# Reordering of the Vector engine's step in the second layer's expert stage: norm statistics interleaved with the combine and final norm of finished rows

A Trainium2 kernel in raw Bass, reviewed for correctness before it was run.

## The reference

~~~python
import numpy as np
import jax
import jax.numpy as jnp
def _softmax(x, axis=-1):
    return jax.nn.softmax(x, axis=axis)
def _gelu(x):
    return jax.nn.gelu(x, approximate=True)
def _silu(x):
    return jax.nn.silu(x)
def _sigmoid(x):
    return jax.nn.sigmoid(x)
def _layernorm(x, axis=-1, eps=1e-05):
    m = jnp.mean(x, axis=axis, keepdims=True)
    v = jnp.var(x, axis=axis, keepdims=True)
    return (x - m) / jnp.sqrt(v + eps)
def _scatter_add(tgt, idx, src, axis=0):
    return tgt.at[idx].add(src)
def _segment_sum(src, seg, n):
    return jax.ops.segment_sum(src, seg, n)
kernel_name = 'mk_flamingo_gated_d2_seqx_r4_b9a48d'
def setup_inputs(seed: int=0):
    np.random.seed(seed)
    _w = jnp.asarray
    def _rec_inputs():
        import jax
        import jax.numpy as jnp
        _rk = jax.random.key(seed)
        x = -0.0002928 + 1 * jax.random.normal(jax.random.fold_in(_rk, 1), (16, 112, 256), jnp.float32)
        _lenS = 112 - jax.random.randint(jax.random.fold_in(_rk, 7), (16,), 0, max(1, 112 // 4) + 1, jnp.int32)
        _lenS2 = 375 - jax.random.randint(jax.random.fold_in(_rk, 8), (16,), 0, max(1, 375 // 4) + 1, jnp.int32)
        _ctx_1024P = jax.random.normal(jax.random.fold_in(_rk, 11), (16, 16, 256), jnp.float32)
        _ctx_1024c = jax.random.dirichlet(jax.random.fold_in(_rk, 511), 0.3 * jnp.ones((16,), jnp.float32), (16, 375))
        _ctx_1024t = jnp.einsum('bsk,bkd->bsd', _ctx_1024c, _ctx_1024P)
        _ctx_1024t = _ctx_1024t * jax.lax.rsqrt(jnp.mean(jnp.square(_ctx_1024t)) + 1e-12) * 0.953939
        ctx_1024 = -1.39393e-06 + 0.999914 * (_ctx_1024t + 0.3 * jax.random.normal(jax.random.fold_in(_rk, 611), (16, 375, 256), jnp.float32))
        _g = jax.random.normal(jax.random.fold_in(_rk, 9001), (2, 2), jnp.float32)
        _g = jnp.sign(_g) * jnp.maximum(jnp.abs(_g), 1.0) + (_g == 0) * 1.0
        g_xattn = _g[0]
        g_ffn = _g[1]
        return (x, ctx_1024, g_xattn, g_ffn)
    x, ctx_1024, g_xattn, g_ffn = _rec_inputs()
    def _L0_xattn_setup():
        import jax, jax.numpy as jnp
        import numpy as np
        HIDDEN = 256
        NUM_HEADS = 16
        HEAD_DIM = HIDDEN // NUM_HEADS
        key = jax.random.key(seed)
        ks = jax.random.split(key, 10)
        B, T, S = (2, 512, 512)
        sc = 1.0 / np.sqrt(HIDDEN)
        inp = {'tgt': jax.random.normal(ks[0], (B, T, HIDDEN), jnp.float32), 'src': jax.random.normal(ks[1], (B, S, HIDDEN), jnp.float32), 'Wq': jax.random.normal(ks[2], (NUM_HEADS, HIDDEN, HEAD_DIM), jnp.float32) * sc, 'bq': jnp.zeros((NUM_HEADS, HEAD_DIM), jnp.float32), 'Wk': jax.random.normal(ks[3], (NUM_HEADS, HIDDEN, HEAD_DIM), jnp.float32) * sc, 'bk': jnp.zeros((NUM_HEADS, HEAD_DIM), jnp.float32), 'Wv': jax.random.normal(ks[4], (NUM_HEADS, HIDDEN, HEAD_DIM), jnp.float32) * sc, 'bv': jnp.zeros((NUM_HEADS, HEAD_DIM), jnp.float32), 'Wo': jax.random.normal(ks[5], (HIDDEN, HIDDEN), jnp.float32) * sc, 'bo': jnp.zeros((HIDDEN,), jnp.float32)}
        return inp
    _L0_xattn_all = _L0_xattn_setup()
    _L0_xattn_in = {k: v for k, v in _L0_xattn_all.items() if k in ('Wq', 'bq', 'Wk', 'bk', 'Wv', 'bv', 'Wo', 'bo')}
    del _L0_xattn_all
    def _L0_ffn_setup():
        import jax, jax.numpy as jnp
        import numpy as np
        D_MODEL = 256
        HIDDEN = 512
        E_ROUTED = 14
        E_SHARED = 2
        TOP_K = 2
        EPS = 1e-09
        RMS_EPS = 1.1920929e-07
        def _ffn(xn, rw, W1, W2):
            ms = jnp.mean(xn * xn, axis=-1, keepdims=True)
            h = xn * jax.lax.rsqrt(ms + RMS_EPS) * rw
            return jax.nn.silu(h @ W1) @ W2
        key = jax.random.key(seed)
        ks = jax.random.split(key, 9)
        B, T = (2, 256)
        x = jax.random.normal(ks[0], (B, T, D_MODEL), dtype=jnp.float32)
        router_w = jax.random.normal(ks[1], (D_MODEL, E_ROUTED), dtype=jnp.float32) * 0.006
        rms_w = jnp.ones((E_ROUTED, D_MODEL), dtype=jnp.float32)
        w1 = jax.random.normal(ks[2], (E_ROUTED, D_MODEL, HIDDEN), dtype=jnp.float32) * 0.02
        w2 = jax.random.normal(ks[3], (E_ROUTED, HIDDEN, D_MODEL), dtype=jnp.float32) * 0.02
        rms_w_s = jnp.ones((E_SHARED, D_MODEL), dtype=jnp.float32)
        w1_s = jax.random.normal(ks[4], (E_SHARED, D_MODEL, HIDDEN), dtype=jnp.float32) * 0.02
        w2_s = jax.random.normal(ks[5], (E_SHARED, HIDDEN, D_MODEL), dtype=jnp.float32) * 0.02
        return {'x': x, 'router_w': router_w, 'rms_w': rms_w, 'w1': w1, 'w2': w2, 'rms_w_s': rms_w_s, 'w1_s': w1_s, 'w2_s': w2_s}
    _L0_ffn_all = _L0_ffn_setup()
    _L0_ffn_in = {k: v for k, v in _L0_ffn_all.items() if k in ('router_w', 'rms_w', 'w1', 'w2', 'rms_w_s', 'w1_s', 'w2_s')}
    del _L0_ffn_all
    def _L1_xattn_setup():
        import jax, jax.numpy as jnp
        import numpy as np
        C = 256
        B, SQ, SKV = (4, 512, 512)
        key = jax.random.key(seed)
        ks = jax.random.split(key, 10)
        s = 1.0 / np.sqrt(C)
        return {'x': jax.random.normal(ks[0], (B, SQ, C), jnp.float32), 'content_embeddings': jax.random.normal(ks[1], (B, SKV, C), jnp.float32), 'Wq': jax.random.normal(ks[2], (C, C), jnp.float32) * s, 'bq': jnp.zeros((C,), jnp.float32), 'Wk': jax.random.normal(ks[3], (C, C), jnp.float32) * s, 'bk': jnp.zeros((C,), jnp.float32), 'Wv': jax.random.normal(ks[4], (C, C), jnp.float32) * s, 'bv': jnp.zeros((C,), jnp.float32), 'Wo': jax.random.normal(ks[5], (C, C), jnp.float32) * s, 'bo': jnp.zeros((C,), jnp.float32)}
    _L1_xattn_all = _L1_xattn_setup()
    _L1_xattn_in = {k: v for k, v in _L1_xattn_all.items() if k in ('Wq', 'bq', 'Wk', 'bk', 'Wv', 'bv', 'Wo', 'bo')}
    del _L1_xattn_all
    def _L1_ffn_setup():
        import jax, jax.numpy as jnp
        import numpy as np
        EPS_LN = 1e-05
        EPS_GATE = 1e-08
        def layer_norm(x, gamma, beta):
            mu = jnp.mean(x, axis=-1, keepdims=True)
            var = jnp.mean(jnp.square(x - mu), axis=-1, keepdims=True)
            return (x - mu) * jax.lax.rsqrt(var + EPS_LN) * gamma + beta
        key = jax.random.key(seed)
        ks = jax.random.split(key, 8)
        B, S, D, E, H = (4, 1024, 256, 4, 512)
        s_in = 1.0 / np.sqrt(D)
        s_h = 1.0 / np.sqrt(H)
        return {'h': jax.random.normal(ks[0], (B, S, D), dtype=jnp.float32), 'router_w': jax.random.uniform(ks[1], (E, D), jnp.float32, -s_in, s_in), 'rn_g': jnp.ones((D,), jnp.float32), 'rn_b': jnp.zeros((D,), jnp.float32), 'w1': jax.random.uniform(ks[2], (E, D, H), jnp.float32, -s_in, s_in), 'ln_g': jnp.ones((E, H), jnp.float32), 'ln_b': jnp.zeros((E, H), jnp.float32), 'w2': jax.random.uniform(ks[3], (E, H, D), jnp.float32, -s_h, s_h), 'on_g': jnp.ones((D,), jnp.float32), 'on_b': jnp.zeros((D,), jnp.float32)}
    _L1_ffn_all = _L1_ffn_setup()
    _L1_ffn_in = {k: v for k, v in _L1_ffn_all.items() if k in ('router_w', 'rn_g', 'rn_b', 'w1', 'ln_g', 'ln_b', 'w2', 'on_g', 'on_b')}
    del _L1_ffn_all
    return {'x': x, 'ctx_1024': ctx_1024, 'g_xattn': g_xattn, 'g_ffn': g_ffn, 'L0_xattn_Wq': _L0_xattn_in['Wq'], 'L0_xattn_bq': _L0_xattn_in['bq'], 'L0_xattn_Wk': _L0_xattn_in['Wk'], 'L0_xattn_bk': _L0_xattn_in['bk'], 'L0_xattn_Wv': _L0_xattn_in['Wv'], 'L0_xattn_bv': _L0_xattn_in['bv'], 'L0_xattn_Wo': _L0_xattn_in['Wo'], 'L0_xattn_bo': _L0_xattn_in['bo'], 'L0_ffn_router_w': _L0_ffn_in['router_w'], 'L0_ffn_rms_w': _L0_ffn_in['rms_w'], 'L0_ffn_w1': _L0_ffn_in['w1'], 'L0_ffn_w2': _L0_ffn_in['w2'], 'L0_ffn_rms_w_s': _L0_ffn_in['rms_w_s'], 'L0_ffn_w1_s': _L0_ffn_in['w1_s'], 'L0_ffn_w2_s': _L0_ffn_in['w2_s'], 'L1_xattn_Wq': _L1_xattn_in['Wq'], 'L1_xattn_bq': _L1_xattn_in['bq'], 'L1_xattn_Wk': _L1_xattn_in['Wk'], 'L1_xattn_bk': _L1_xattn_in['bk'], 'L1_xattn_Wv': _L1_xattn_in['Wv'], 'L1_xattn_bv': _L1_xattn_in['bv'], 'L1_xattn_Wo': _L1_xattn_in['Wo'], 'L1_xattn_bo': _L1_xattn_in['bo'], 'L1_ffn_router_w': _L1_ffn_in['router_w'], 'L1_ffn_rn_g': _L1_ffn_in['rn_g'], 'L1_ffn_rn_b': _L1_ffn_in['rn_b'], 'L1_ffn_w1': _L1_ffn_in['w1'], 'L1_ffn_ln_g': _L1_ffn_in['ln_g'], 'L1_ffn_ln_b': _L1_ffn_in['ln_b'], 'L1_ffn_w2': _L1_ffn_in['w2'], 'L1_ffn_on_g': _L1_ffn_in['on_g'], 'L1_ffn_on_b': _L1_ffn_in['on_b']}
def reference(x, ctx_1024, g_xattn, g_ffn, L0_xattn_Wq, L0_xattn_bq, L0_xattn_Wk, L0_xattn_bk, L0_xattn_Wv, L0_xattn_bv, L0_xattn_Wo, L0_xattn_bo, L0_ffn_router_w, L0_ffn_rms_w, L0_ffn_w1, L0_ffn_w2, L0_ffn_rms_w_s, L0_ffn_w1_s, L0_ffn_w2_s, L1_xattn_Wq, L1_xattn_bq, L1_xattn_Wk, L1_xattn_bk, L1_xattn_Wv, L1_xattn_bv, L1_xattn_Wo, L1_xattn_bo, L1_ffn_router_w, L1_ffn_rn_g, L1_ffn_rn_b, L1_ffn_w1, L1_ffn_ln_g, L1_ffn_ln_b, L1_ffn_w2, L1_ffn_on_g, L1_ffn_on_b):
    import jax
    import jax.numpy as jnp
    def _L0_xattn_ref(tgt, src, Wq, bq, Wk, bk, Wv, bv, Wo, bo):
        import jax, jax.numpy as jnp
        import numpy as np
        HIDDEN = 256
        NUM_HEADS = 16
        HEAD_DIM = HIDDEN // NUM_HEADS
        q = jnp.einsum('btd,hdk->bhtk', tgt, Wq) + bq[None, :, None, :]
        k = jnp.einsum('bsd,hdk->bhsk', src, Wk) + bk[None, :, None, :]
        v = jnp.einsum('bsd,hdk->bhsk', src, Wv) + bv[None, :, None, :]
        scale = 1.0 / jnp.sqrt(jnp.asarray(HEAD_DIM, q.dtype))
        scores = jnp.einsum('bhtk,bhsk->bhts', q, k) * scale
        weights = jax.nn.softmax(scores, axis=-1)
        out = jnp.einsum('bhts,bhsk->bhtk', weights, v)
        B, H, T, Dh = out.shape
        h = out.transpose(0, 2, 1, 3).reshape(B, T, H * Dh)
        return h @ Wo + bo
    def _L0_ffn_ref(x, router_w, rms_w, w1, w2, rms_w_s, w1_s, w2_s):
        import jax, jax.numpy as jnp
        import numpy as np
        D_MODEL = 256
        HIDDEN = 512
        E_ROUTED = 14
        E_SHARED = 2
        TOP_K = 2
        EPS = 1e-09
        RMS_EPS = 1.1920929e-07
        def _ffn(xn, rw, W1, W2):
            ms = jnp.mean(xn * xn, axis=-1, keepdims=True)
            h = xn * jax.lax.rsqrt(ms + RMS_EPS) * rw
            return jax.nn.silu(h @ W1) @ W2
        B, T, D = x.shape
        N = B * T
        xf = x.reshape(N, D)
        gates = jax.nn.softmax(xf @ router_w, axis=-1)
        top_v, top_i = jax.lax.top_k(gates, TOP_K)
        masked = jnp.zeros_like(gates).at[jnp.arange(N)[:, None], top_i].set(top_v)
        masked = masked / (masked.sum(axis=-1, keepdims=True) + EPS)
        routed = jax.vmap(lambda rw_, W1_, W2_: _ffn(xf, rw_, W1_, W2_))(rms_w, w1, w2)
        routed_out = jnp.einsum('end,ne->nd', routed, masked)
        shared = jax.vmap(lambda rw_, W1_, W2_: _ffn(xf, rw_, W1_, W2_))(rms_w_s, w1_s, w2_s).sum(0)
        return (routed_out + shared).reshape(B, T, D)
    def _L1_xattn_ref(x, content_embeddings, Wq, bq, Wk, bk, Wv, bv, Wo, bo):
        import jax, jax.numpy as jnp
        import numpy as np
        C = 256
        B, SQ, SKV = (4, 512, 512)
        queries = x @ Wq.T + bq
        keys = content_embeddings @ Wk.T + bk
        values = content_embeddings @ Wv.T + bv
        scale = 1.0 / jnp.sqrt(jnp.asarray(C, x.dtype))
        scores = jnp.einsum('bqc,bkc->bqk', queries, keys) * scale
        attn = jax.nn.softmax(scores, axis=-1)
        attended = jnp.einsum('bqk,bkc->bqc', attn, values)
        out = x + attended
        return out @ Wo.T + bo
    def _L1_ffn_ref(h, router_w, rn_g, rn_b, w1, ln_g, ln_b, w2, on_g, on_b):
        import jax, jax.numpy as jnp
        import numpy as np
        EPS_LN = 1e-05
        EPS_GATE = 1e-08
        def layer_norm(x, gamma, beta):
            mu = jnp.mean(x, axis=-1, keepdims=True)
            var = jnp.mean(jnp.square(x - mu), axis=-1, keepdims=True)
            return (x - mu) * jax.lax.rsqrt(var + EPS_LN) * gamma + beta
        D = h.shape[-1]
        h_norm = layer_norm(h, rn_g, rn_b)
        g = jax.nn.softmax(jnp.einsum('bsd,ed->bse', h_norm, router_w), axis=-1)
        top2_w, top2_idx = jax.lax.top_k(g, 2)
        top2_w = top2_w / (jnp.sum(top2_w, axis=-1, keepdims=True) + EPS_GATE)
        hid = jnp.einsum('bsd,edh->bseh', h, w1)
        hid = jax.nn.relu(layer_norm(hid, ln_g, ln_b))
        expert_out = jnp.einsum('bseh,ehd->bsed', hid, w2)
        idx = jnp.broadcast_to(top2_idx[..., None], top2_idx.shape + (D,))
        top2_out = jnp.take_along_axis(expert_out, idx, axis=-2)
        out = jnp.sum(top2_out * top2_w[..., None], axis=-2)
        return layer_norm(out, on_g, on_b)
    x = x + jnp.tanh(g_xattn[0]) * _L0_xattn_ref(_layernorm(x, axis=-1), ctx_1024, L0_xattn_Wq, L0_xattn_bq, L0_xattn_Wk, L0_xattn_bk, L0_xattn_Wv, L0_xattn_bv, L0_xattn_Wo, L0_xattn_bo)
    x = x + jnp.tanh(g_ffn[0]) * _L0_ffn_ref(_layernorm(x, axis=-1), L0_ffn_router_w, L0_ffn_rms_w, L0_ffn_w1, L0_ffn_w2, L0_ffn_rms_w_s, L0_ffn_w1_s, L0_ffn_w2_s)
    x = x + jnp.tanh(g_xattn[1]) * _L1_xattn_ref(_layernorm(x, axis=-1), ctx_1024, L1_xattn_Wq, L1_xattn_bq, L1_xattn_Wk, L1_xattn_bk, L1_xattn_Wv, L1_xattn_bv, L1_xattn_Wo, L1_xattn_bo)
    x = x + jnp.tanh(g_ffn[1]) * _L1_ffn_ref(_layernorm(x, axis=-1), L1_ffn_router_w, L1_ffn_rn_g, L1_ffn_rn_b, L1_ffn_w1, L1_ffn_ln_g, L1_ffn_ln_b, L1_ffn_w2, L1_ffn_on_g, L1_ffn_on_b)
    return x
_drawn_inputs = setup_inputs
def setup_inputs(seed=0):
    import zlib
    import numpy as np
    out = dict(_drawn_inputs(seed))
    spreads = {'g_ffn': (-1.0, 0.2),
     'L0_xattn_bq': (0.0, 0.1),
     'L0_xattn_bk': (0.0, 0.1),
     'L0_xattn_bv': (0.0, 0.1),
     'L0_xattn_bo': (0.0, 0.1),
     'L0_ffn_rms_w': (1.0, 0.2),
     'L0_ffn_rms_w_s': (1.0, 0.2),
     'L1_xattn_bq': (0.0, 0.1),
     'L1_xattn_bk': (0.0, 0.1),
     'L1_xattn_bv': (0.0, 0.1),
     'L1_xattn_bo': (0.0, 0.1),
     'L1_ffn_rn_g': (1.0, 0.2),
     'L1_ffn_rn_b': (0.0, 0.1),
     'L1_ffn_ln_g': (1.0, 0.2),
     'L1_ffn_ln_b': (0.0, 0.1),
     'L1_ffn_on_g': (1.0, 0.2),
     'L1_ffn_on_b': (0.0, 0.1)}
    factors = {}
    for name, (base, spread) in spreads.items():
        noise = np.random.default_rng([zlib.crc32(name.encode()), seed]).standard_normal(out[name].shape)
        drawn = base * np.exp(spread * noise) if base else spread * noise
        out[name] = jnp.asarray(drawn.astype(out[name].dtype))
    for name, factor in factors.items():
        out[name] = (out[name] * factor).astype(out[name].dtype)
    return out
~~~

## The kernel before

This version passed the check below.

Parts that the change does not touch are left out, as marked.

~~~python
from contextlib import ExitStack
import concourse.bass as bass
from concourse import mybir
ALU = mybir.AluOpType
ACT = mybir.ActivationFunctionType
AX = mybir.AxisListType.X
F32 = mybir.dt.float32
BF16 = mybir.dt.bfloat16
U32 = mybir.dt.uint32
P = 128
B, T, D = 16, 112, 256
S, SC, C = 375, 3, 125
KD = D // P
H, DH = 16, 16
N = B * T
GB = 4
NG = B // GB
GT = GB * T
HID = 512
HM = HID // P
E0, E0S, E1 = 14, 2, 4
QW = 2 * T
LN_EPS = 1e-5
RMS_EPS = 1.1920929e-07
L0_GATE_EPS, L1_GATE_EPS = 1e-9, 1e-8
NBLK = (2 * N - E0 - (2 * N - E0) % P) // P + E0
# ... lines 27 to 37 left out
class Core:
    def __init__(self, nc, ctx):
# ... lines 40 to 45 left out
        self.filled = nc.alloc_semaphore(name="filled")
        self.dispatched = nc.alloc_semaphore(name="dispatched")
# ... lines 48 to 56 left out
        self.ps = ctx.enter_context(nc.psum_tensor("ps", [P, 8, 512], F32))
    def sb(self, name, shape, dt, ctx=None):
        return (ctx or self.ctx).enter_context(self.nc.sbuf_tensor(name, shape, dt))
    def sem(self, name):
        self.sems.append(self.nc.alloc_semaphore(name=name))
# ... lines 62 to 77 left out
def l0_attention(nc, k, a, xd):
    with ExitStack() as ctx:
        sb = lambda name, shape, dt: k.sb("a0_" + name, shape, dt, ctx)
        sem = lambda name: k.sem("a0_" + name)
        JJ = P // (2 * DH)
        NJ = KD * JJ
# ... lines 84 to 90 left out
        SIDE, KEYS, DOT = P // 2, 3 * DH, 3 * DH + 2
        stkQ = sb("stkQ", [P, JJ, B, KD, T], BF16)
        stkK = sb("stkK", [P, 4, JJ, KD, S], BF16)
        QS = sb("QS", [P, 2, B, KD, T], BF16)
        KS = sb("KS", [P, 2, 2, KD, S], BF16)
# ... lines 96 to 98 left out
        VW, QH = 32, 4
        NH = H // QH
        V = sb("V", [C, 4, SC, H, VW], F32)
        HH = H // 2
# ... lines 103 to 109 left out
        ONES = 200
# ... lines 111 to 117 left out
        LAST, TAIL = NG - 1, B - (NG - 1)
        psA = lambda g, t: k.ps[:, 2 if g == LAST and t else 7, :GT]
        psY = lambda n: k.ps[:T, 4 + n % GB if n // GB == LAST else 7, :D]
        FILL = -(-NBLK // B)
# ... lines 122 to 124 left out
        PB = 4
# ... lines 126 to 149 left out
        PIECES = [(jj, h, a, part) for a, part in ((0, 0), (1, 1), (2, 0)) for jj in range(JJ) for h in range(2)]
        K_SP, K_POOL = PIECES[0::3], PIECES[1::3] + PIECES[2::3]
        SP_IN, POOL_IN = 16 * len(K_SP), 16 * len(K_POOL)
        K_SP_EVEN, K_POOL_EVEN = PIECES[0::2], PIECES[1::2]
# ... lines 154 to 159 left out
        Q_PIECES = [(jj, h, i, part) for jj in range(JJ) for i, part in ((0, 0), (1, 0), (2, 1)) for h in range(2)]
        TASKS, LAG = 4, 2
        Q_TURN = (GB + B) // 2
        Q_ACT, Q_POOL = Q_PIECES[0::3], Q_PIECES[1::3] + Q_PIECES[2::3]
# ... lines 164 to 197 left out
        with nc.Block(no_gpsimd_drain=True) as block:
# ... lines 199 to 610 left out
            def _(dve):
# ... lines 612 to 664 left out
                def minus_maxima(n, half):
# ... lines 666 to 669 left out
                    nc.vector.scalar_tensor_tensor(cneg[:, n.odd, half, 1, :], psT[:HH, :], -1.0, cneg[:, n.odd, half, 0, :],
                                                   ALU.mult, ALU.subtract).then_inc(turn_free, 1)
                def finish(b, g):
                    dve.wait_ge(o_full, b.b * NH + g + 1)
                    nc.vector.reciprocal(rden[:, g % 2, :], psO[:, :, DH]).then_inc(rden_done, 1)
# ... lines 675 to 688 left out
                def emit(p, b, n, ws, x, l):
# ... lines 690 to 692 left out
                    for s in range(NJ):
# ... lines 694 to 703 left out
                        if row is not None and s % 2 == 1:
                            finish(row, g)
                        if o is not None and s in (1, 3):
                            rows_low(o, s // 2)
# ... lines 708 to 735 left out
def skewed(eng, emit):
    PEEL = 4
# ... lines 738 to 744 left out
def route(nc, k, name, router_dram, E, gate, eps, factor, ctx, rms=None, affine=None):
    EP = max(E, 8)
# ... lines 747 to 752 left out
    L = sb("L", [T, B, EP], F32)
# ... lines 754 to 838 left out
QK_PRODUCT = 3
class Ahead:
    KEEP = 2
    def __init__(self, nc, k, ctx):
# ... lines 843 to 850 left out
        self.w_in, self.wv_in, self.b_in, self.bo_in = (nc.alloc_semaphore(name=f"ahead_{n}") for n in ("w", "wv", "b", "bo"))
        self.cT_in = [nc.alloc_semaphore(name=f"ahead_ct{i}") for i in range(self.KEEP)]
# ... lines 853 to 859 left out
SLOTS_S = (E0, E0 - 1)
# ... lines 861 to 874 left out
SH = B // 2
UNITS = 2 * SH + NBLK
def l0_experts(nc, k, a, xd, yd, filled, ahead):
    with ExitStack() as ctx:
        sb = lambda name, shape, dt: k.sb("f0_" + name, shape, dt, ctx)
        sem = lambda name: k.sem("f0_" + name)
        E = E0
        NRAW = 2
# ... lines 883 to 912 left out
        LOADS = l0_loads()
# ... lines 914 to 933 left out
        RANK_AT, EXPERTS_AT = 0, 4
        FIRST_LOADS = 3
        LOW_POOL = 3
        XG_AHEAD = 6
# ... lines 938 to 1362 left out
HB = B // 2
NB1 = (2 * HB * T - E1 - (2 * HB * T - E1) % P) // P + E1
MOST = -(-HB * T // P)
# ... lines 1366 to 1450 left out
def l1_attention(nc, k, a, yd, xd, f1, ahead):
    with ExitStack() as ctx:
        sb = lambda name, shape, dt: k.sb("a1_" + name, shape, dt, ctx)
        sem = lambda name: k.sem("a1_" + name)
        NP = B // 2
        SCALE = D ** -0.5
        CT, CR = 4, 4
# ... lines 1458 to 1460 left out
        A = [sb(f"A{p}", [P, KD, D], BF16) for p in ("hi", "lo")]
        V = sb("V", [P, KD, D], F32)
        W = [sb(f"W{p}", [P, KD, D + 1], BF16) for p in ("hi", "lo")]
# ... lines 1464 to 1488 left out
        LOG = KD * 2 * T
# ... lines 1490 to 1498 left out
        SPLIT_FROM, LOW_FROM = 3, 4
        AGAIN, CHOOSE, RANK, SCATTER, LATE = 10, 12, 13, 13, 5
        SCATTERS = {13: 4, 14: 5, 16: 1, 17: 6}
        AGAIN_LAST = 17
# ... lines 1503 to 1518 left out
        FIRST, LAST = -6, B + 6
# ... lines 1520 to 1950 left out
def l1_experts(nc, k, a, f1, xd, yd):
    with ExitStack() as ctx:
# ... lines 1953 to 1955 left out
        BLOCKS = 2 * NB1
        RING, AHEAD = 4, 6
# ... lines 1958 to 1973 left out
         gates_done, beta_done, first_done, sum_done, fst_done, fvar_done, fstd_done, frstd_done, scale_done, x_done, stored, warmed) = (
            sem(s) for s in ("epsset", "xfull", "xhi", "xlo", "upfull", "st", "var", "std", "rstd", "shift", "z", "tfull",
                             "relu", "yfull", "yout", "expready", "exp", "mb", "rankdone", "rankread", "pos",
                             "bexp", "step", "gates", "beta", "first", "sum", "fst", "fvar", "fstd", "frstd", "scale",
                             "x", "stored", "warmed"))
        rank = k.ps[:T, 5, D:D + (HB + 1) * E1].rearrange("p (b e) -> p b e", e=E1)
        block_at = lambda n: n if 0 <= n < BLOCKS else None
        STEPS = range(-2, BLOCKS + 5)
        GATES, RANK, PLACE, SCATTER = 0, 1, 2, 3
        GATHER, COMBINE = NB1 + 4, NB1 + 6
        gathers_of = lambda n: (n - GATHER) // 2 if n >= GATHER and (n - GATHER) % 2 == 0 and (n - GATHER) // 2 < HB else None
        first_of = lambda n: (n - COMBINE) // 2 if n >= COMBINE and (n - COMBINE) % 2 == 0 and (n - COMBINE) // 2 < HB else None
        second_of = lambda n: first_of(n - 1)
        STORE = NB1 + 11
        with nc.Block(no_gpsimd_drain=True) as block:
            @block.sync
            def _(sp):
                def store(j):
                    sp.wait_ge(x_done, j + 1)
                    sp.dma_start(a["out"][j], k.xs[:, j, :]).then_inc(stored, 16)
                late = list(range(B))
                for b in range(BLOCKS + AHEAD):
                    if b < BLOCKS:
                        if b % NB1 == 0:
                            sp.wait_ge(k.dispatched, 16 * 2 * HB * (b // NB1 + 1))
                        if b >= RING:
                            sp.wait_ge(x_full, b - RING + 1)
                        sp.dma_start(xg[:, b % RING, :], xd[b * P:(b + 1) * P, :]).then_inc(xg_in[b % RING], 16)
                    d = b - AHEAD
                    if d >= 0:
                        sp.wait_ge(y_out, d + 1)
                        sp.dma_start(yd[d * P:(d + 1) * P, :], yo[:, d % 3, :]).then_inc(y_st[d % 3], 16)
                    if b >= STORE and (b - STORE) % 2 == 0:
                        store(late.pop(0))
                for j in late:
                    store(j)
                sp.wait_ge(stored, 16 * B)
            @block.tensor
            def _(pe):
                expert = {}
                def expert_of(s):
                    return pe.value_load(f1.bexp[0:1, s // NB1, s % NB1:s % NB1 + 1], min_val=0, max_val=E1 - 1)
                def turned(g):
                    pe.wait_ge(xg_in[g % RING], 16 * (g // RING + 1))
                    at_least(pe, x_lo, g - 1)
                    for t in range(KD):
                        last = nc.tensor.transpose(k.ps[:, 6 + g % 2, t * P:(t + 1) * P], xg[:, g % RING, t * P:(t + 1) * P], k.ident[:])
                    last.then_inc(x_full, 1)
                def up(s):
                    pe.wait_ge(x_lo, s + 1)
                    at_least(pe, z_done, s - 1)
                    e = expert[s]
                    three_products(nc, k.ps[:, s % 2, :], [(xgT[0][:, s % 2, t, :], xgT[1][:, s % 2, t, :]) for t in range(KD)],
                                   [tuple(w[:, bass.ds(e, 1), t, :].rearrange("p o n -> p (o n)") for w in w1)
                                    for t in range(KD)]).then_inc(up_full, 1)
                def turn_hidden(t):
                    pe.wait_ge(z_done, t + 1)
                    at_least(pe, relu_done, HM * (t - 1))
                    for m in range(HM):
                        last = nc.tensor.transpose(k.ps[:, 2 + t % 2, m * P:(m + 1) * P], z[:, t % 2, m * P:(m + 1) * P], k.ident[:])
                    last.then_inc(t_full, 1)
                def down(m):
                    pe.wait_ge(relu_done, HM * m + HM)
                    at_least(pe, y_out, m - 1)
                    if m == 1:
                        pe.wait_ge(rank_read, 1)
                    e = expert.pop(m)
                    for i in range(HM):
                        last = nc.tensor.matmul(k.ps[:, 4 + m % 2, 0:D], rf[:, m % 2, i, :],
                                                w2[:, bass.ds(e, 1), i, :].rearrange("p o n -> p (o n)"), start=i == 0, stop=i == HM - 1)
                    last.then_inc(y_full, 1)
                expert[0] = expert_of(0)
                for n in STEPS:
                    g, s, t, m = (block_at(n + d) for d in (2, 0, -1, -2))
                    if n == RANK:
                        pe.wait_ge(mb_done, 1)
                        rank_products(nc, f1, rank).then_inc(rank_done, 1)
                    if s is not None:
                        up(s)
                        if s + 1 < BLOCKS:
                            if s + 1 == NB1:
                                pe.wait_ge(bexp_done, 1)
                            expert[s + 1] = expert_of(s + 1)
                    if t is not None:
                        turn_hidden(t)
                    if g is not None:
                        turned(g)
                    if m is not None:
                        down(m)
            @block.scalar
            def _(act):
                act.wait_ge(eps_set, 1)
                def x_high(g):
                    act.wait_ge(x_full, g + 1)
                    at_least(act, up_full, g - 1)
                    nc.scalar.activation(xgT[0][:, g % 2], k.ps[:, 6 + g % 2, 0:KD * P].rearrange("p (t n) -> p t n", t=KD),
                                         ACT.Copy).then_inc(x_hi, 1)
                def deviation(s):
                    act.wait_ge(var_done, s + 1)
                    at_least(act, rstd_done, s - 1)
                    nc.scalar.activation(std[:, s % 2:s % 2 + 1], mv[:, s % 2, 1:2], ACT.Sqrt, bias=eps[:, 0:1]).then_inc(std_done, 1)
                def relu(t, e, chunks):
                    for i in chunks:
                        nc.scalar.activation(rf[:, t % 2, i, :], k.ps[:, 2 + t % 2, i * P:(i + 1) * P], ACT.Relu,
                                             bias=ln[:, 1, bass.ds(e, 1), i], scale=ln[:, 0, bass.ds(e, 1), i]).then_inc(relu_done, 1)
                def normed(s):
                    act.wait_ge(shift_done, s + 1)
                    at_least(act, t_full, s - 1)
                    nc.scalar.activation(z[:, s % 2, :], k.ps[:, s % 2, :], ACT.Identity, bias=shift[:, s % 2:s % 2 + 1],
                                         scale=rstd[:, s % 2:s % 2 + 1]).then_inc(z_done, 1)
                def first(j):
                    if j == 0:
                        act.wait_ge(gates_done, 1)
                    act.wait_ge(yg_in[j], 32)
                    nc.scalar.activation(acc[:, j, :], yg[:, 0, j, :], ACT.Copy, scale=f1.gate[:, 0, j:j + 1]).then_inc(first_done, 1)
                def last_deviation(j):
                    act.wait_ge(fvar_done, j + 1)
                    nc.scalar.activation(fstd[:, j:j + 1], fmv[:, j, 1:2], ACT.Sqrt, bias=eps[:T, 0:1]).then_inc(fstd_done, 1)
                act.wait_ge(exp_ready, 1)
                nc.scalar.activation(f1.EX[:], f1.L[:], ACT.Exp).then_inc(exp_done, 1)
                nc.scalar.activation(warm[:], eps[:, 0:1], ACT.Sqrt).then_inc(warmed, 1)
                for n in STEPS:
                    g, s, t = (block_at(n + d) for d in (2, 0, -1))
                    if t is not None:
                        if t == NB1:
                            act.wait_ge(bexp_done, 1)
                        e = act.value_load(f1.bexp[0:1, t // NB1, t % NB1:t % NB1 + 1], min_val=0, max_val=E1 - 1)
                        act.wait_ge(t_full, t + 1)
                        at_least(act, y_full, t - 1)
                        relu(t, e, range(0, HM // 2))
                    if s is not None:
                        deviation(s)
                    if t is not None:
                        relu(t, e, range(HM // 2, HM))
                    if s is not None:
                        normed(s)
                    if g is not None:
                        x_high(g)
                    if first_of(n) is not None:
                        first(first_of(n))
                    if second_of(n) is not None:
                        last_deviation(second_of(n))
                for j in range(HB, B + 1):
                    if j < B:
                        first(j)
                    if j > HB:
                        last_deviation(j - 1)
            @block.gpsimd
            def _(pool):
                rows = [(i, b) for b in range(HB, B) for i in range(2)]
                def scatter(i, b):
                    nc.gpsimd.indirect_dma_start(
                        out=xd, out_offset=bass.IndirectOffsetOnAxis(f1.pos[:, i, b:b + 1], 0),
                        in_=k.xn[:, b, :], in_offset=None, bounds_check=NBLK * P - 1, oob_is_err=True).then_inc(k.dispatched, 16)
                def gather(j):
                    written = NB1 if j < HB else BLOCKS
                    for i in range(2):
                        nc.gpsimd.indirect_dma_start(
                            out=yg[:, i, j, :], out_offset=None, in_=yd[0:written * P, :],
                            in_offset=bass.IndirectOffsetOnAxis(f1.pos[:, i, j:j + 1], 0),
                            bounds_check=written * P - 1, oob_is_err=True).then_inc(yg_in[j], 16)
                def add_beta(j):
                    nc.gpsimd.tensor_tensor(k.xs[:, j, :], k.xs[:, j, :], on[:, 1, :], ALU.add).then_inc(beta_done, 1)
                plain = list(range(B))
                for n in STEPS:
                    t = block_at(n - 1)
                    if t is not None:
                        pool.wait_ge(relu_done, HM * t + HM)
                    if n == SCATTER:
                        pool.wait_ge(pos_done, 1)
                    if n >= SCATTER and rows:
                        scatter(*rows.pop(0))
                        scatter(*rows.pop(0))
                    elif plain and n >= 1:
                        add_beta(plain.pop(0))
                    if gathers_of(n) is not None:
                        j = gathers_of(n)
                        if j == 0:
                            for i in range(3):
                                pool.wait_ge(y_st[i], 16 * len(range(i, NB1, 3)))
                        gather(j)
                for i in range(3):
                    pool.wait_ge(y_st[i], 16 * len(range(i, BLOCKS, 3)))
                for j in range(HB, B):
                    gather(j)
            @block.vector
            def _(dve):
                link = linker(dve, step)
                tt, ts, stt = nc.vector.tensor_tensor, nc.vector.tensor_scalar, nc.vector.scalar_tensor_tensor
                nc.vector.memset(eps[:], LN_EPS).then_inc(eps_set, 1)
                def x_low(g):
                    dve.wait_ge(x_hi, g + 1)
                    tt(xgT[1][:, g % 2], k.ps[:, 6 + g % 2, 0:KD * P].rearrange("p (t n) -> p t n", t=KD), xgT[0][:, g % 2],
                       ALU.subtract).then_inc(x_lo, 1)
                def moments(s):
                    dve.wait_ge(up_full, s + 1)
                    nc.vector.bn_stats(stats[:, s % 2, :], k.ps[:, s % 2, :]).then_inc(st_done, 1)
                    at_least(dve, std_done, s - 1)
                    dve.wait_ge(st_done, s + 1)
                    nc.vector.bn_aggr(mv[:, s % 2, :], stats[:, s % 2, :]).then_inc(var_done, 1)
                    dve.wait_ge(std_done, s + 1)
                    at_least(dve, z_done, s - 1)
                    nc.vector.reciprocal(rstd[:, s % 2:s % 2 + 1], std[:, s % 2:s % 2 + 1]).then_inc(rstd_done, 1)
                    dve.wait_ge(rstd_done, s + 1)
                    stt(shift[:, s % 2:s % 2 + 1], mv[:, s % 2, 0:1], -1.0, rstd[:, s % 2:s % 2 + 1],
                        ALU.mult, ALU.mult).then_inc(shift_done, 1)
                def out(m):
                    dve.wait_ge(y_full, m + 1)
                    if m >= 3:
                        dve.wait_ge(y_st[m % 3], 16 * (m // 3))
                    nc.vector.tensor_copy(yo[:, m % 3, :], k.ps[:, 4 + m % 2, 0:D]).then_inc(y_out, 1)
                def combine(j):
                    dve.wait_ge(yg_in[j], 32)
                    dve.wait_ge(first_done, j + 1)
                    stt(acc[:, j, :], yg[:, 1, j, :], f1.gate[:, 1, j:j + 1], acc[:, j, :], ALU.mult, ALU.add).then_inc(sum_done, 1)
                    dve.wait_ge(sum_done, j + 1)
                    nc.vector.bn_stats(fstats[:, j, :], acc[:, j, :]).then_inc(fst_done, 1)
                    dve.wait_ge(fst_done, j + 1)
                    nc.vector.bn_aggr(fmv[:, j, :], fstats[:, j, :]).then_inc(fvar_done, 1)
                def finish(j):
                    dve.wait_ge(fvar_done, j + 1)
                    stt(acc[:, j, :], acc[:, j, :], fmv[:, j, 0:1], on[:, 0, :], ALU.subtract, ALU.mult).then_inc(scale_done, 1)
                    dve.wait_ge(fstd_done, j + 1)
                    nc.vector.reciprocal(frstd[:, j:j + 1], fstd[:, j:j + 1]).then_inc(frstd_done, 1)
                    dve.wait_ge(frstd_done, j + 1)
                    dve.wait_ge(scale_done, j + 1)
                    dve.wait_ge(beta_done, j + 1)
                    stt(k.xs[:, j, :], acc[:, j, :], frstd[:, j:j + 1], k.xs[:, j, :], ALU.mult, ALU.add).then_inc(x_done, 1)
                shifted_logits(nc, k, f1, link, 1, f1.logits[:, f1.half(1)]).then_inc(exp_ready, 1)
                dve.wait_ge(exp_ready, 1)
                pick_first(nc, f1, link, 1)
                pick_second(nc, f1, link, 1).then_inc(mb_done, 1)
                for n in STEPS:
                    g, s, t, m = (block_at(n + d) for d in (2, 0, -1, -2))
                    if n == RANK:
                        dve.wait_ge(rank_done, 1)
                        nc.vector.tensor_copy(f1.rank[:], rank).then_inc(rank_read, 1)
                    if s is not None:
                        moments(s)
                    if m is not None:
                        out(m)
                    if g is not None:
                        x_low(g)
                    if n == GATES:
                        dve.wait_ge(exp_done, 1)
                        gates(nc, f1, link).then_inc(gates_done, 1)
                        dve.wait_ge(gates_done, 1)
                    if n == PLACE:
                        dve.wait_ge(rank_read, 1)
                        bases(nc, f1, link, 1)
                        places(nc, f1, link, 1).then_inc(pos_done, 1)
                        block_experts(nc, f1, link, 1).then_inc(bexp_done, 1)
                    if first_of(n) is not None:
                        combine(first_of(n))
                    if second_of(n) is not None:
                        finish(second_of(n))
                for j in range(HB, B + 1):
                    if j < B:
                        combine(j)
                    if j > HB:
                        finish(j - 1)
def store(nc, k, out):
    stored = k.sem("stored")
    with nc.Block(no_gpsimd_drain=True) as block:
        @block.sync
        def _(sp):
            sp.dma_start(out.rearrange("b t d -> t b d"), k.xs[:]).then_inc(stored, 16)
            sp.wait_ge(stored, 16)
def build(nc, a, out, stages=4):
    a = dict(a, out=out)
    with ExitStack() as ctx:
        k = Core(nc, ctx)
        xd = nc.dram_tensor("f0_xd", (NBLK * P, D), F32, kind="Internal").ap()
        yd = nc.dram_tensor("f0_yd", (NBLK * P, D), F32, kind="Internal").ap()
        l0_attention(nc, k, a, xd)
        k.release()
        ahead = Ahead(nc, k, ctx)
        if stages >= 2:
            l0_experts(nc, k, a, xd, yd, k.filled, ahead)
            k.release()
        if stages >= 3:
            ahead.features(k, ctx, "a1_cT")
            f1 = Ready(nc, k, ctx)
            l1_attention(nc, k, a, yd, xd, f1, ahead)
            k.release()
        if stages >= 4:
            y1 = nc.dram_tensor("f1_yd", (2 * NB1 * P, D), F32, kind="Internal").ap()
            l1_experts(nc, k, a, f1, xd, y1)
        else:
            store(nc, k, out)
def kernel(**inputs):
    import numpy as np
    import concourse.bacc as bacc
    from concourse import mybir as m
    from concourse.bass_utils import run_bass_kernel_spmd
    keep = np.ascontiguousarray
    by_feature = lambda v: keep(np.reshape(v, (KD, P)).T)
    of = {n: np.asarray(v) for n, v in inputs.items()}
    a = {"x": of["x"], "ctx": of["ctx_1024"], "ctxT": np.transpose(of["ctx_1024"], (0, 2, 1)),
         "g_xattn": of["g_xattn"], "g_ffn": of["g_ffn"], "L1_Wk": of["L1_xattn_Wk"]}
    for n in ("Wq", "Wk", "Wv"):
        a["L0_" + n] = np.reshape(np.transpose(of["L0_xattn_" + n], (1, 0, 2)), (D, D))
    a["L0_Wo"] = of["L0_xattn_Wo"]
    for n in ("Wq", "Wv"):
        a["L1_" + n] = of["L1_xattn_" + n]
    a["L1_Wo"] = of["L1_xattn_Wo"].T
    for layer in ("L0", "L1"):
        for n in ("bq", "bk", "bv"):
            a[f"{layer}_{n}"] = by_feature(of[f"{layer}_xattn_{n}"])
        a[f"{layer}_bo"] = of[f"{layer}_xattn_bo"]
    for n in ("router_w", "w1", "w2", "w1_s", "w2_s"):
        a["F0_" + n] = of["L0_ffn_" + n]
    for n in ("rms_w", "rms_w_s"):
        v = of["L0_ffn_" + n]
        a["F0_" + n] = np.transpose(np.reshape(v, (v.shape[0], KD, P)), (2, 0, 1))
    for n in ("w1", "w2", "on_g", "on_b"):
        a["F1_" + n] = of["L1_ffn_" + n]
    a["F1_router_w"] = of["L1_ffn_router_w"].T
    for n in ("rn_g", "rn_b"):
        a["F1_" + n] = by_feature(of["L1_ffn_" + n])
    for n in ("ln_g", "ln_b"):
        a["F1_" + n] = np.transpose(np.reshape(of["L1_ffn_" + n], (E1, HM, P)), (2, 0, 1))
    a = {n: keep(v) for n, v in a.items()}
    nc = bacc.Bacc("TRN2", target_bir_lowering=False, num_devices=1)
    args = {n: nc.dram_tensor(n, v.shape, m.dt.from_np(v.dtype), kind="ExternalInput").ap() for n, v in a.items()}
    out = nc.dram_tensor("out", (B, T, D), m.dt.float32, kind="ExternalOutput").ap()
    build(nc, args, out)
    return run_bass_kernel_spmd(nc, [a], core_ids=[0]).results[0]["out"]
~~~

## The change

In the Vector engine's program for `l1_experts`, three chains of small dependent instructions are cut in two: `moments`/`shifted`, `combine`/`sum_moments` and `finish`/`add_normed`. Within a step, the first halves of the row combine and the final norm run between a block's `bn_aggr` and its `reciprocal`. The Vector engine then has work to do while the Scalar engine computes the square root for that block. The arithmetic and the buffers stay as they were; only the order of instructions on one engine moves.

~~~diff
--- before.py
+++ after.py
@@ -2170,8 +2170,9 @@
                     nc.vector.bn_stats(stats[:, s % 2, :], k.ps[:, s % 2, :]).then_inc(st_done, 1)
                     at_least(dve, std_done, s - 1)
                     dve.wait_ge(st_done, s + 1)
                     nc.vector.bn_aggr(mv[:, s % 2, :], stats[:, s % 2, :]).then_inc(var_done, 1)
+                def shifted(s):
                     dve.wait_ge(std_done, s + 1)
                     at_least(dve, z_done, s - 1)
                     nc.vector.reciprocal(rstd[:, s % 2:s % 2 + 1], std[:, s % 2:s % 2 + 1]).then_inc(rstd_done, 1)
                     dve.wait_ge(rstd_done, s + 1)
@@ -2185,15 +2186,17 @@
                 def combine(j):
                     dve.wait_ge(yg_in[j], 32)
                     dve.wait_ge(first_done, j + 1)
                     stt(acc[:, j, :], yg[:, 1, j, :], f1.gate[:, 1, j:j + 1], acc[:, j, :], ALU.mult, ALU.add).then_inc(sum_done, 1)
+                def sum_moments(j):
                     dve.wait_ge(sum_done, j + 1)
                     nc.vector.bn_stats(fstats[:, j, :], acc[:, j, :]).then_inc(fst_done, 1)
                     dve.wait_ge(fst_done, j + 1)
                     nc.vector.bn_aggr(fmv[:, j, :], fstats[:, j, :]).then_inc(fvar_done, 1)
                 def finish(j):
                     dve.wait_ge(fvar_done, j + 1)
                     stt(acc[:, j, :], acc[:, j, :], fmv[:, j, 0:1], on[:, 0, :], ALU.subtract, ALU.mult).then_inc(scale_done, 1)
+                def add_normed(j):
                     dve.wait_ge(fstd_done, j + 1)
                     nc.vector.reciprocal(frstd[:, j:j + 1], fstd[:, j:j + 1]).then_inc(frstd_done, 1)
                     dve.wait_ge(frstd_done, j + 1)
                     dve.wait_ge(scale_done, j + 1)
@@ -2209,8 +2212,14 @@
                         dve.wait_ge(rank_done, 1)
                         nc.vector.tensor_copy(f1.rank[:], rank).then_inc(rank_read, 1)
                     if s is not None:
                         moments(s)
+                    if first_of(n) is not None:
+                        combine(first_of(n))
+                    if second_of(n) is not None:
+                        finish(second_of(n))
+                    if s is not None:
+                        shifted(s)
                     if m is not None:
                         out(m)
                     if g is not None:
                         x_low(g)
@@ -2223,16 +2232,18 @@
                         bases(nc, f1, link, 1)
                         places(nc, f1, link, 1).then_inc(pos_done, 1)
                         block_experts(nc, f1, link, 1).then_inc(bexp_done, 1)
                     if first_of(n) is not None:
-                        combine(first_of(n))
+                        sum_moments(first_of(n))
                     if second_of(n) is not None:
-                        finish(second_of(n))
+                        add_normed(second_of(n))
                 for j in range(HB, B + 1):
                     if j < B:
                         combine(j)
+                        sum_moments(j)
                     if j > HB:
                         finish(j - 1)
+                        add_normed(j - 1)
 def store(nc, k, out):
     stored = k.sem("stored")
     with nc.Block(no_gpsimd_drain=True) as block:
         @block.sync
~~~

## The check

The check is the build for the chip, then a run in the instruction-level simulator with its race detector on. The run must end, and the outputs must be finite and agree with the reference within bounds. The ways it can end:

A. it passes
B. a data race: two accesses to the same memory (SBUF, PSUM or DRAM) that nothing orders, a PSUM bank conflict among them
C. a semaphore race: a wait that different increments can meet, or an increment or clear that is not ordered with a wait and can change what the wait sees
D. deadlock or hang: instructions wait on each other for ever, whether the build finds the cycle, the simulator stops, or the run times out
E. NaN or inf turns up in an output or on the way
F. wrong values: finite, but they differ from the reference by more than the check allows
G. a read of memory that was never written or still holds another tile's data, or an access out of bounds
H. the build refuses the kernel: no space, an operand or instruction that the hardware rules do not allow, or a check of the builder such as low-precision accumulation
I. the chip stops the program with an error

## The review, before the run

**Constants.** HB = 8 and T = 112, so 2·HB·T = 1792. NB1 = (1792 − 4 − 124)/128 + 4 = 17 and BLOCKS = 34. `GATHER = NB1 + 4` is 21, `COMBINE = NB1 + 6` is 23, and `STEPS` runs from −2 to 38. `first_of(n)` is 0 at n = 23, 1 at 25, and so on to 7 at 37. `s = block_at(n)` is a real block up to n = 33. For j = 0 to 5, a combine therefore shares a step with a live block `s`.

**Order across engines in such a step (least trusted).** At n = 23 the Vector engine now issues `moments(23)`, `combine(0)`, then `shifted(23)`.
- `combine(0)` holds at `dve.wait_ge(first_done, j + 1)`, so it needs `first_done` ≥ 1.
- The only increment of `first_done` is in the Scalar engine's `first(j)`. In the unchanged Scalar loop, `first(first_of(n))` comes after `normed(s)` and `x_high(g)` of the same step.
- `normed(23)` holds at `act.wait_ge(shift_done, s + 1)`, so it needs `shift_done` ≥ 24.
- The only increment of `shift_done` is the last `stt` of `shifted`. `shifted(23)` stands behind `combine(0)` in the Vector queue, so the count is 23.

This is a cycle. Vector waits for `first(0)`, which is behind `normed(23)`, which waits for `shifted(23)`, which is behind Vector's own wait. Both queues run in program order. No earlier step calls `first`, because `first_of(22)` is None.

In the old order `combine` was last in the step, after the `shift_done` increment, so the cycle did not exist.

**Is the step reached?** Up to n = 22 the new order equals the old one, because `shifted` follows `moments` with nothing between. At n = 21 Pool issues `gather(0)` after the `y_st` waits for blocks 0 to 16. SP stores block 16 at b = 22, needing `y_out` ≥ 17, and the count reaches 21 after step 22. So `yg_in[0]` reaches 32 and the first wait of `combine(0)` passes. The second never does.

The other engines then stop too:
- PE stops in `turn_hidden(23)` at `z_done` ≥ 24.
- Pool stops at `relu_done` ≥ 96, with 92 reached.
- SP stops at `y_out` ≥ 22.

**The other moved pieces.**
- `finish(j)` before `shifted` waits only on `fvar_done`, which `sum_moments(j)` sets on the Vector engine one step earlier. No cycle.
- `add_normed(j)` waits for `fstd_done` from `last_deviation(j)`, at the end of the Scalar step. It stands after `shifted`, so it is safe.
- In the tail loop for j from HB to B no block is live, and Scalar's `first(j)` then `last_deviation(j - 1)` matches the waits.
- For j = 6 and 7 (n = 35 and 37) `s` is None, so these alone would be harmless.

**Data order.** The Trainium skill's page "VectorE: DVE Perf Modes" says that consecutive Vector instructions do not make a read after a write safe without a semaphore. Each split keeps its wait: `sum_done` before `bn_stats`, `fvar_done` before `finish`, and `scale_done`, `frstd_done` and `beta_done` before the last `stt`.
- `acc`, `fmv`, `fstats` and `frstd` are indexed by j, so no slot is reused.
- `mv`, `std`, `rstd` and `shift` alternate by `s % 2`, with their `at_least` guards kept in the same order.
- The PSUM banks read by `moments`, `out` and `x_low` keep their guards.

**Counts, shapes and numerics.** Each semaphore receives as many increments as before. Operands, dtypes and arithmetic are unchanged, and the build sees no new instruction form.

Chances: A 2%, B 1%, C 0.5%, D 95%, E 0.3%, F 0.4%, G 0.3%, H 0.3%, I 0.2%.

Forecast: D

## The result

The version deadlocked.

~~~text
DeadlockException: Deadlock detected!
simulate(): machine quiescent with 7 timeline(s) still parked — deadlock:
  core 0 I-14773: parked on SemWait { wait: SyncWait { sync_type: semaphore, id: 145, ant_name: Some("f1_yout"), wait_mode: sem_ge_imm, wait_value: Some(22), wait_reg: None }, receive_overhead_ns: 0 }
  core 0 I-16498: parked on SemWait { wait: SyncWait { sync_type: semaphore, id: 141, ant_name: Some("f1_z"), wait_mode: sem_ge_imm, wait_value: Some(24), wait_reg: None }, receive_overhead_ns: 12 }
  core 0 I-18860: parked on SemWait { wait: SyncWait { sync_type: semaphore, id: 140, ant_name: Some("f1_shift"), wait_mode: sem_ge_imm, wait_value: Some(24), wait_reg: None }, receive_overhead_ns: 4 }
  core 0 I-19812: parked on SemWait { wait: SyncWait { sync_type: semaphore, id: 143, ant_name: Some("f1_relu"), wait_mode: sem_ge_imm, wait_value: Some(96), wait_reg: None }, receive_overhead_ns: 35 }
  core 0 I-19815: parked on DeviceAcquire { device: Engine { engine: Pool, component: WAIT_STAGE }, role: OTHER, parts: DeviceParts { mask: 65535, mode: 0 } }
  core 0 I-20327: parked on SemWait { wait: SyncWait { sync_type: semaphore, id: 156, ant_name: Some("f1_first"), wait_mode: sem_ge_imm, wait_value: Some(1), wait_reg: None }, receive_overhead_ns: 7 }
  core 0 I-20329: parked on DeviceAcquire { device: Engine { engine: DVE, component: WAIT_STAGE }, role: OTHER, parts: DeviceParts { mask: 65535, mode: 0 } }
  Core 0: DVE waits for ACT, ACT waits for DVE.
  The program has branches, so an instruction said to be still to come may never run.
  Core 0: DVE is stuck at I-20327 (TensorScalarPtr, kernel.py:2189): f1_first (Sem156) is 0 and must be >= 1. ACT I-18867 (Activation, kernel.py:2088) would add 1, but comes 5 instructions after I-18860, where ACT is stuck; 15 more instructions would add to it.
  Core 0: ACT is stuck at I-18860 (EventSemaphore, just before kernel.py:2082): f1_shift (Sem140) is 23 and must be >= 24. DVE I-20332 (TensorScalarPtr, kernel.py:2179) would add 1, but comes 3 instructions after I-20327, where DVE is stuck; 10 more instructions would add to it.
  Core 0: PL is stuck at I-19812 (TensorTensor, kernel.py:2136): f1_relu (Sem143) is 92 and must be >= 96. ACT I-18891 (Activation, kernel.py:2077) would add 1, but comes 11 instructions after I-18860, where ACT is stuck; 43 more instructions would add to it.
[cut]
~~~

## The repair

A later version passed the same check. Against the failing version:

~~~diff
--- before.py
+++ after.py
@@ -1972,25 +1972,26 @@
         (eps_set, x_full, x_hi, x_lo, up_full, st_done, var_done, std_done, rstd_done, shift_done, z_done, t_full, relu_done,
          y_full, y_out, exp_ready, exp_done, mb_done, rank_done, rank_read, pos_done, bexp_done, step,
          gates_done, beta_done, first_done, sum_done, fst_done, fvar_done, fstd_done, frstd_done, scale_done, x_done, stored, warmed) = (
             sem(s) for s in ("epsset", "xfull", "xhi", "xlo", "upfull", "st", "var", "std", "rstd", "shift", "z", "tfull",
                              "relu", "yfull", "yout", "expready", "exp", "mb", "rankdone", "rankread", "pos",
                              "bexp", "step", "gates", "beta", "first", "sum", "fst", "fvar", "fstd", "frstd", "scale",
                              "x", "stored", "warmed"))
         rank = k.ps[:T, 5, D:D + (HB + 1) * E1].rearrange("p (b e) -> p b e", e=E1)
         block_at = lambda n: n if 0 <= n < BLOCKS else None
-        STEPS = range(-2, BLOCKS + 5)
+        STEPS = range(-2, BLOCKS + 6)
         GATES, RANK, PLACE, SCATTER = 0, 1, 2, 3
         GATHER, COMBINE = NB1 + 4, NB1 + 6
         gathers_of = lambda n: (n - GATHER) // 2 if n >= GATHER and (n - GATHER) % 2 == 0 and (n - GATHER) // 2 < HB else None
         first_of = lambda n: (n - COMBINE) // 2 if n >= COMBINE and (n - COMBINE) % 2 == 0 and (n - COMBINE) // 2 < HB else None
         second_of = lambda n: first_of(n - 1)
-        STORE = NB1 + 11
+        third_of = lambda n: first_of(n - 2)
+        STORE = NB1 + 12
         with nc.Block(no_gpsimd_drain=True) as block:
             @block.sync
             def _(sp):
                 def store(j):
                     sp.wait_ge(x_done, j + 1)
                     sp.dma_start(a["out"][j], k.xs[:, j, :]).then_inc(stored, 16)
                 late = list(range(B))
                 for b in range(BLOCKS + AHEAD):
                     if b < BLOCKS:
@@ -2095,30 +2096,30 @@
                 for n in STEPS:
                     g, s, t = (block_at(n + d) for d in (2, 0, -1))
                     if t is not None:
                         if t == NB1:
                             act.wait_ge(bexp_done, 1)
                         e = act.value_load(f1.bexp[0:1, t // NB1, t % NB1:t % NB1 + 1], min_val=0, max_val=E1 - 1)
                         act.wait_ge(t_full, t + 1)
                         at_least(act, y_full, t - 1)
                         relu(t, e, range(0, HM // 2))
+                    if third_of(n) is not None:
+                        last_deviation(third_of(n))
                     if s is not None:
                         deviation(s)
                     if t is not None:
                         relu(t, e, range(HM // 2, HM))
                     if s is not None:
                         normed(s)
                     if g is not None:
                         x_high(g)
                     if first_of(n) is not None:
                         first(first_of(n))
-                    if second_of(n) is not None:
-                        last_deviation(second_of(n))
                 for j in range(HB, B + 1):
                     if j < B:
                         first(j)
                     if j > HB:
                         last_deviation(j - 1)
             @block.gpsimd
             def _(pool):
                 rows = [(i, b) for b in range(HB, B) for i in range(2)]
                 def scatter(i, b):
@@ -2207,41 +2208,41 @@
                 pick_first(nc, f1, link, 1)
                 pick_second(nc, f1, link, 1).then_inc(mb_done, 1)
                 for n in STEPS:
                     g, s, t, m = (block_at(n + d) for d in (2, 0, -1, -2))
                     if n == RANK:
                         dve.wait_ge(rank_done, 1)
                         nc.vector.tensor_copy(f1.rank[:], rank).then_inc(rank_read, 1)
                     if s is not None:
                         moments(s)
-                    if first_of(n) is not None:
-                        combine(first_of(n))
                     if second_of(n) is not None:
-                        finish(second_of(n))
+                        combine(second_of(n))
+                    if third_of(n) is not None:
+                        finish(third_of(n))
                     if s is not None:
                         shifted(s)
                     if m is not None:
                         out(m)
                     if g is not None:
                         x_low(g)
                     if n == GATES:
                         dve.wait_ge(exp_done, 1)
                         gates(nc, f1, link).then_inc(gates_done, 1)
                         dve.wait_ge(gates_done, 1)
                     if n == PLACE:
                         dve.wait_ge(rank_read, 1)
                         bases(nc, f1, link, 1)
                         places(nc, f1, link, 1).then_inc(pos_done, 1)
                         block_experts(nc, f1, link, 1).then_inc(bexp_done, 1)
-                    if first_of(n) is not None:
-                        sum_moments(first_of(n))
                     if second_of(n) is not None:
-                        add_normed(second_of(n))
+                        sum_moments(second_of(n))
+                    if third_of(n) is not None:
+                        add_normed(third_of(n))
                 for j in range(HB, B + 1):
                     if j < B:
                         combine(j)
                         sum_moments(j)
                     if j > HB:
                         finish(j - 1)
                         add_normed(j - 1)
 def store(nc, k, out):
     stored = k.sem("stored")
~~~

## Which parts matter

Each of these was run through the same check:

- the repair without its part at lines 2114 to 2115 (from `if second_of(n) is not None:`) of the failing version: failed with a data race ("RaceCondition: Single-core race (core 0) / WRITE(f1_fstd) without proper synchronization with prior op WRITE(f1_fstd) which is Activation instruction #863, but this WRITE is only synchronized with Activation instructions through #862. / Prior Instruction I-18941 : ACT Activation wait:S[f1_fvar]>=1 out=[dt.float32@f1_fstd_set:[[16, 112], [1, 1]]] in=[dt.float32@f1_fmv_set+1:[[32, 112], [1, 1]], dt.float32@f1_eps_set:[[2, 112], [1, 1]], 1, 0] func=ActivationFunctionType.Sqrt  update:S[f1_fstd]++1")
- only the part of the repair at lines 1981 to 1981 (from `STEPS = range(-2, BLOCKS + 5)`) of the failing version: deadlocked, as before
- only the part of the repair at lines 1987 to 1987 (from `STORE = NB1 + 11`) of the failing version: deadlocked, as before
- only the part of the repair at lines 2114 to 2115 (from `if second_of(n) is not None:`) of the failing version: deadlocked, as before
- the repair without its part at lines 1981 to 1981 (from `STEPS = range(-2, BLOCKS + 5)`) of the failing version: deadlocked, as before
- the repair without its part at lines 2104 to 2104 (from `if s is not None:`) of the failing version: deadlocked, as before

## Why

**The fault.** The change placed `combine(first_of(n))` ahead of `shifted(s)` in the Vector engine's step. The Scalar engine's step was left as it was, with `first(first_of(n))` after `normed(s)`.

**Order in the code.** `COMBINE` is 23, so `first_of(23)` is 0, and 23 is a live block.
- Vector, step 23: `moments(23)`, then `combine(0)`, then `shifted(23)`.
- Scalar, step 23: `deviation(23)`, then `normed(23)`, `x_high(25)`, `first(0)`.

Vector stops in `combine(0)` on `dve.wait_ge(first_done, j + 1)`, which needs 1. The first increment of `first_done` is in `first(0)`, behind `normed(23)`. Scalar stops in `normed(23)` on `act.wait_ge(shift_done, s + 1)`, which needs 24. The 24th increment is the last `stt` of `shifted(23)`, behind `combine(0)`. Each engine waits for an increment that stands later in the other's queue.

The tool says the same: "f1_first (Sem156) is 0 and must be >= 1" on DVE at line 2189, and "f1_shift (Sem140) is 23 and must be >= 24" on ACT. The counts fit: 23 + 1 + "10 more" gives 34 blocks, and 0 + 1 + "15 more" gives 16 rows. The other parked waits follow: f1_z at 24, f1_yout at 22, and f1_relu at 92 = 4 × 23 where 96 is needed.

**What the repair removes.** On Vector, `combine` moves to `second_of(n)`. Row 0 is combined in step 24, and `first(0)` ends Scalar's step 23, which needs nothing of Vector later than `shifted(23)`. The dependency now runs backwards in steps, so the cycle is gone. This cures the fault; no check is weakened.

With `combine` and `sum_moments` one step later, `finish` and `add_normed` move to `third_of(n)`. The remaining parts follow from that shift:
- `STEPS` gains one trip. Row 7 is finished where `third_of(39)` is 7, and the old range ends at 38. The repair without this part deadlocked. By reading, `add_normed(8)` then waits for `frstd_done` ≥ 9 when only eight reciprocals have run. That run's parked waits are not shown.
- `last_deviation(third_of(n))` is added near the start of Scalar's step, and the old call at its end is removed. Without the added call the kernel deadlocked: by reading, `add_normed(0)` waits for `fstd_done` ≥ 1, and the first increment left is in the tail loop, behind steps that need Vector. Without the removal each of rows 0 to 7 is written twice, and the check reported a race of WRITE(f1_fstd) against WRITE(f1_fstd).
- `STORE` moves by one to match the later `x_done`. By reading it is scheduling only. The repair without it was not run.

The parts for `STEPS`, `STORE` and the removal of the old `last_deviation` call, each alone, still deadlocked, as they must, because none touches the order of `combine` and `shifted`.

**What is not settled.** The Vector part alone was not run. By reading, `last_deviation` could have stayed at the end of Scalar's step 24, since `sum_moments(0)` needs nothing later from Scalar; not run. Putting `combine` back after `shifted` would also break the cycle; not run.

## On a chip

A chip would hang too: the page "PSUM — Partial Sum Buffer" says the Scalar and Vector queues are strict FIFO, so neither engine can reach the increment that the other needs. The page "Debugging Trainium Hangs" lists unsatisfiable semaphore waits as a cause of hangs, which the runtime reports as `NRT_TIMEOUT` or as status 1204. No run on a chip is shown.

## The review in hindsight

The review was right, and its cause is the one the tool names. The deciding step was to set the changed Vector order beside the unchanged Scalar loop: "`first(first_of(n))` comes after `normed(s)` and `x_high(g)` of the same step."

It then put numbers to it at n = 23, giving `first_done` 0 against 1 and `shift_done` 23 against 24. It checked that the step is reached, since `yg_in[0]` can be met. The tool shows DVE stuck on f1_first, which agrees.

Its forecast of the other stops also matches the parked list: f1_z at 24, f1_relu 92 against 96, f1_yout at 22. It cleared `finish` and `add_normed` separately, which left `combine` as the one moved piece at fault. No real flaw shows.

## What to carry to other kernels

When instructions are moved earlier in one engine's loop, list each wait that moves with them and find the increment in the other engine's program for the same trip. If that increment stands behind a wait that the moved code now delays, the two engines lock at the first trip in which both pieces are live. When a stage is shifted to a later trip instead, check that the loop still has a trip for the last item and that every partner of the stage still runs exactly once for each item: here a missing trip or a missing call deadlocked, and a doubled call raced.
